# A change to a kernel

A Trainium2 kernel in raw Bass. Each change is traced through the code before it is run; then its result is given, and at the end why.

## The inputs

From the reference program:

~~~python
kernel_name = 'mk_adaln_d1_jaxref_r4_c97d4c'
~~~

The reference program's inputs, by name, type and shape:

~~~text
L0_attn_x: float32 [2, 2048, 256]
L0_attn_rms_mix_w: float32 [256]
L0_attn_rms_ffn_w: float32 [256]
L0_attn_Wg: float32 [256, 256]
L0_attn_bg: float32 [256]
L0_attn_Wv: float32 [256, 256]
L0_attn_bv: float32 [256]
L0_attn_Wd: float32 [256, 256]
L0_attn_bd: float32 [256]
L0_attn_W_gate: float32 [768, 256]
L0_attn_W_up: float32 [768, 256]
L0_attn_W_out: float32 [256, 768]
L0_ffn_router_w: float32 [256, 8]
L0_ffn_w1: float32 [8, 256, 704]
L0_ffn_v1: float32 [8, 256, 704]
L0_ffn_w2: float32 [8, 704, 256]
L0_ffn_bias: float32 [256]
L0_c: float32 [2, 256]
L0_wmod: float32 [256, 1536]
~~~

## The kernel

This version passes the check below. Parts that the changes do not touch are left out, as marked.

~~~python
from contextlib import ExitStack
import numpy as np
import concourse.bass as bass
from concourse import mybir
P = 128
B, S, D = 2, 2048, 256
T = B * S
KD = D // P
BLK = 512
TPB = BLK // P
NBLK = T // BLK
FA = 768
KFA = FA // P
E, F, TOPK = 8, 704, 2
# ... lines 15 to 17 left out
FH = F // 2
ROW = D + E + 1
REGION = T + P
ROWS = E * REGION + P
# ... lines 22 to 31 left out
C_ID, C_TRI, C_IOTA, C_OFF, C_TOK, C_PAD = 0, P, 2 * P, 2 * P + TPB * E, 2 * P + TPB * E + E, 2 * P + TPB * E + E + B * TPB
C_TILE = C_PAD + 1
C_BUF = C_TILE + 1
C_N = C_BUF + E
V_BIAS, V_MIX, V_FFN, V_N = 0, 3 * KD, 4 * KD, 5 * KD
TAB_EXPERT, TAB_ROW, TAB_SPLIT, TAB_LOAD, TAB_BEFORE, TAB_BUF, TAB_N = 0, 1, 2, 3, 4, 5, 6
M_S1, M_A1, M_S2, M_A2, M_GBB, M_N = 0, 1, 2, 3, 4, 5
def constants():
# ... lines 40 to 42 left out
    c[:, C_TRI:C_TRI + P] = p[:, None] < p[None, :]
    c[:, C_IOTA:C_IOTA + TPB * E] = np.tile(np.arange(E), TPB)
    c[:, C_OFF:C_OFF + E] = np.arange(E) * REGION
    for b in range(B):
        for i in range(TPB):
            c[:, C_TOK + b * TPB + i] = b * S + i * P + p
    c[:, C_PAD] = T + p
# ... lines 50 to 52 left out
class Block512:
    def __init__(self, n, turn=None):
        self.n, self.turn = n, turn
        self.par = n % 2
        self.v = n if turn is None else turn * 2 + n
        self.half = n // 2 if turn is None else turn + n // 2
    def near(self, d):
        return Block512(self.n + d, self.turn)
def ring_plan(banks):
    order = []
    for r in range(NBLK + 2):
        if r < NBLK:
            order += [("gvd", r, k) for k in range(3 * KD)]
        if r >= 2:
            order += [("out", r - 2, k) for k in range(2)]
        if 1 <= r <= NBLK:
            order += [("gu", r - 1, k) for k in range(2 * KFA)]
    return {u: (n % banks, order[n - banks] if n >= banks else None) for n, u in enumerate(order)}
def adaln_moe_kernel(nc, x, gvd_t, gu_t, out_t, vecs, cond_t, wmod, bias, router, w13, w2, consts, out):
    RING = 5
    ring = ring_plan(RING)
# ... lines 74 to 82 left out
    with ctx:
        def sem(name):
            return ctx.enter_context(nc.semaphore(name))
        raw = at("raw", [P, 2 * EXPW], F32, base)
        keep = ((C_N + B * 2 * D + P + E + ROW + 2) * 4 + 6 * 32 + 31) // 32 * 32
        top_at = nc.sbuf_usable_end // 32 * 32 - keep
        place[0] = top_at
        cn = at("cn", [P, C_N], F32)
        gates = at("gates", [P, B, 2, D], F32)
        tab = at("tab", [P, P], I32)
        counts_i = at("counts_i", [P, E], I32)
        pad_rows = at("pad_rows", [P, ROW], F32)
# ... lines 95 to 97 left out
        x_moe = at("x_moe", [P, SLOTS, ROW], F32)
# ... lines 99 to 107 left out
        gvd_raw = at("gvd_raw", [P, KD, 3 * D], F32)
# ... lines 109 to 114 left out
        hid_hi, hid_lo = (at(f"hid_{s}", [P, KFA, BLK], F32R) for s in ("hi", "lo"))
        gu_raw = at("gu_raw", [P, KD, 2 * FA], F32, hid_at)
        wmod_sb = at("wmod_sb", [P, KD, 6 * D], F32, hid_at + KD * 2 * FA * 4)
        out_raw = at("out_raw", [P, KFA * D], F32, base + KD * 3 * D * 4)
        assert hid_at + 2 * KD * 2 * FA * 4 <= place[0]
        xnT_hi, xnT_lo = (at(f"xnT_{s}", [P, KD, BLK], F32R) for s in ("hi", "lo"))
        xn2T_hi, xn2T_lo = (at(f"xn2T_{s}", [P, KD, BLK], F32R) for s in ("hi", "lo"))
        mod = at("mod", [P, B, M_N, D], F32)
# ... lines 123 to 126 left out
        g_raw = at("g_raw", [P, B * 2 * D], F32, place[0])
        xo_sb = at("xo_sb", [P, TPB, D], F32)
        xn_sb = at("xn_sb", [P, TPB, D], F32)
        sg_sb = at("sg_sb", [P, KD, BLK], F32)
        tv_sb = at("tv_sb", [P, KD, BLK], F32)
        dec_sb = at("dec_sb", [P, KD, BLK], F32)
        sig_sb = at("sig_sb", [P, 2, BLK], F32)
        gg_sb = at("gg_sb", [P, 2, BLK], F32)
        hf_sb = at("hf_sb", [P, 2, BLK], F32)
        rows = at("rows", [P, 2, TPB, ROW], F32)
        ct_rep = at("ct_rep", [P, KD * B, P], F32, place[0])
        hT_sb = at("hT_sb", [P, KD, BLK], F32)
        squares = at("squares", [P, TPB, D], F32)
        squares2 = at("squares2", [P, TPB, D], F32)
        vec = at("vec", [P, V_N], F32)
        rw_sb = at("rw_sb", [P, KD, E], F32)
        bias_row = at("bias_row", [P, D], F32)
        ct = at("ct", [P, KD, B], F32)
        ct_sig = at("ct_sig", [P, KD, B], F32)
        carry = at("carry", [P, B, KD], F32)
        tri = at("tri", [P, P], BF16)
# ... lines 148 to 183 left out
        tok_f = at("tok_f", [P, B, TPB], F32)
# ... lines 185 to 196 left out
        ident = cn[:, C_ID:C_ID + P]
        ps = ctx.enter_context(nc.psum_tensor("ps", [P, 8, BLK], F32))
        tp = [ps[:, RING, :], ps[:, RING + 1, :]]
        rt = ps[:, RING + 2, :]
        logits = rt[:, 0:TPB * E].rearrange("p (i e) -> p i e", e=E)
        ranks = rt[:, 64:64 + TPB * E].rearrange("p (i e) -> p i e", e=E)
# ... lines 203 to 215 stand in the diff
        xh, h_scaled, h_ready = sem("xh"), sem("h_scaled"), sem("h_ready")
        ssq_r, ms_r, rms_r, xn_r = sem("ssq_r"), sem("ms_r"), sem("rms_r"), sem("xn_r")
        xnT_t, xnT_h, xnT_l = sem("xnT_t"), sem("xnT_h"), sem("xnT_l")
        gvd_mm, gvd_act = sem("gvd_mm"), sem("gvd_act")
        xs_r, dec_r, scanned, carried = sem("xs_r"), sem("dec_r"), sem("scanned"), sem("carried")
        sT_t, xa_r = sem("sT_t"), sem("xa_r")
        ssq2_r, ms2_r, rms2_r, xn2_r = sem("ssq2_r"), sem("ms2_r"), sem("rms2_r"), sem("xn2_r")
        xn2T_t, xn2T_h, xn2T_l = sem("xn2T_t"), sem("xn2T_h"), sem("xn2T_l")
        gu_mm = sem("gu_mm")
        sig_r, gg_r, hf_r, hid_h, hid_l = (sem(n) for n in ("sig_r", "gg_r", "hf_r", "hid_h", "hid_l"))
        out_mm, xo_r = sem("out_mm"), sem("xo_r")
        x_again_in = sem("x_again_in")
        xg_r, x1_r = sem("xg_r"), sem("x1_r")
        bn2, aggr2, var_eps2, rstd2_r = sem("bn2"), sem("aggr2"), sem("var_eps2"), sem("rstd2_r")
        xh2, h2_scaled, h2_ready = sem("xh2"), sem("h2_scaled"), sem("h2_ready")
        base_r, base_out = sem("base_r"), sem("base_out")
        hT_t, hT_c = sem("hT_t"), sem("hT_c")
        logit_mm, z_r, exp_r, rank_mm = sem("logit_mm"), sem("z_r"), sem("exp_r"), sem("rank_mm")
        route, chosen_r, slots_r = sem("route"), sem("chosen_r"), sem("slots_r")
        scattered = [sem("scattered0"), sem("scattered1")]
        total_mm, tabs, tab_t, tab_ready = (sem(n) for n in ("total_mm", "tabs", "tab_t", "tab_ready"))
        TABS = 11
        slot_steps = sem("slot_steps")
        counted, pads_out = sem("counted"), sem("pads_out")
        we_hi, w13_lo, w2_lo, y_mm = sem("we_hi"), sem("w13_lo"), sem("w2_lo"), sem("y_mm")
        freed = {"gvd": (gvd_act, 3 * KD), "out": (xo_r, 2)}
        def bank(kind, q, k):
            return ps[:, ring[kind, q.n, k][0], :]
        def wait_bank(eng, kind, q, k):
# ... lines 245 to 248 left out
            lq = q.near(ln - q.n)
# ... lines 250 to 266 left out
        def split_w13_hi(act, e, buf, t=None):
# ... lines 268 to 271 left out
            for o, n in PIECES[:2]:
                act.activation(w_moe_hi[:, bass.ds(buf + o, n)], raw[:, bass.ds(buf + o, n)], ACT.Copy).then_inc(we_hi, 1)
        def split_w2_hi(act, e, buf, t=None):
            act.activation(w_moe_hi[:, bass.ds(buf + W13, W2)], raw[:, bass.ds(buf + W13, W2)], ACT.Copy).then_inc(we_hi, 1)
# ... lines 276 to 296 left out
            eng.tensor_tensor(hid_lo[:, m, :], hf_sb[:, m % 2, :], f32(hid_hi[:, m, :]), ALU.subtract).then_inc(hid_l, 1)
        def pad_experts(eng, experts):
            eng.wait_ge(counted, 1)
            for e in experts:
                n = eng.value_load(counts_i[0:1, e:e + 1], min_val=0, max_val=T)
# ... lines 302 to 310 stand in the diff
            for r in range(-1, 3):
                step(r, None)
            with stages.Fori(0, 2, 1) as turn:
                step(3, turn)
                step(4, turn)
            for r in range(7, NBLK + 3):
# ... lines 317 to 319 left out
        def _(sp):
            def load_x(q):
                if q.n >= 1:
                    sp.wait_ge(xh, q.v)
                sp.dma_start(x_sb[:], xf[bass.ds(q.half * BLK + q.par * S, BLK), :]
                             .rearrange("(i p) d -> p i d", p=P)).then_inc(x_in, 16)
            def load_x_again(q):
                if q.n >= 1:
# ... lines 328 to 341 stand in the diff
            def step(r, turn):
                q = Block512(r, turn)
                if 1 <= r + 1 < NBLK:
                    load_x(q.near(1))
                if r == 2:
# ... lines 347 to 349 left out
                if 2 <= r < NBLK + 2:
                    load_x_again(q.near(-2))
            body(step, sp)
            sp.wait_ge(out_mm, NBLK * 2)
# ... lines 354 to 357 left out
            sp.wait_ge(base_out, NBLK * 16)
            sp.wait_ge(pads_out, E * 16)
        @block.tensor
        def _(pe):
            def three(dst, a_hi, a_lo, b_hi, b_lo, first, last):
# ... lines 363 to 375 stand in the diff
                    if q.n >= 4:
                        pe.wait_ge(hT_c, (q.v - 4) * KD + c + 1)
                    elif q.n >= 2:
                        pe.wait_ge(xn2T_l, (q.v - 2) * KD + c + 1)
                    elif q.n >= 1:
                        pe.wait_ge(xnT_l, (q.v - 1) * KD + c + 1)
                    for i in range(TPB):
                        mm = pe.transpose(tp[c][:, i * P:(i + 1) * P], xn_sb[:, i, c * P:(c + 1) * P], ident)
                    mm.then_inc(xnT_t, 1)
            def gvd(q, units):
                for n in units:
                    kind, c = n % 3, n // 3
                    wait_bank(pe, "gvd", q, n)
                    if n == 0:
                        pe.wait_ge(xnT_l, (q.v + 1) * KD)
                    w = slice(kind * D + c * P, kind * D + (c + 1) * P)
                    for k in range(KD):
                        mm = three(bank("gvd", q, n), gvd_hi[:, k, w], gvd_lo[:, k, w],
                                   xnT_hi[:, k, :], xnT_lo[:, k, :], k == 0, k == KD - 1)
                    mm.then_inc(gvd_mm, 1)
            def state_transposes(q):
                pe.wait_ge(carried, (q.v + 1) * KD)
                for u in range(2):
                    if q.n + 1 < NBLK:
# ... lines 400 to 402 left out
                    for i in range(2):
                        for c in range(KD):
                            t = (2 * u + i) * P
                            mm = pe.transpose(tp[u][:, i * D + c * P:i * D + (c + 1) * P],
                                              sg_sb[:, c, t:t + P], ident)
                    mm.then_inc(sT_t, 1)
            def xn2_transposes(q):
                pe.wait_ge(xn2_r, q.v + 1)
                for c in range(KD):
                    pe.wait_ge(xa_r, q.v * 2 + c + 1)
                    for i in range(TPB):
                        mm = pe.transpose(tp[c][:, i * P:(i + 1) * P], xn_sb[:, i, c * P:(c + 1) * P], ident)
                    mm.then_inc(xn2T_t, 1)
            def gate_up(q, m):
                if m == 0:
                    pe.wait_ge(xn2T_l, (q.v + 1) * KD)
                for j in range(2):
                    n = 2 * m + j
                    wait_bank(pe, "gu", q, n)
                    w = slice(j * FA + m * P, j * FA + (m + 1) * P)
                    for k in range(KD):
                        mm = three(bank("gu", q, n), gu_hi[:, k, w], gu_lo[:, k, w],
                                   xn2T_hi[:, k, :], xn2T_lo[:, k, :], k == 0, k == KD - 1)
                    mm.then_inc(gu_mm, 1)
            def ffn_out(q, u):
# ... lines 428 to 430 left out
                for i in range(2):
                    t = slice((2 * u + i) * P, (2 * u + i + 1) * P)
                    for k in range(KFA):
                        mm = three(bank("out", q, u)[:, i * D:(i + 1) * D], hid_hi[:, k, t], hid_lo[:, k, t],
                                   out_hi[:, k, :], out_lo[:, k, :], k == 0, k == KFA - 1)
                mm.then_inc(out_mm, 1)
            def h2_transposes(q):
                pe.wait_ge(h2_ready, q.v + 1)
                for c in range(KD):
                    if q.n + 2 < NBLK:
# ... lines 441 to 443 left out
                    for i in range(TPB):
                        mm = pe.transpose(tp[c][:, i * P:(i + 1) * P], rows[:, q.par, i, c * P:(c + 1) * P], ident)
                    mm.then_inc(hT_t, 1)
            def router_logits(q):
                pe.wait_ge(hT_c, (q.v + 1) * KD)
                pe.wait_ge(slots_r, q.v + 1)
                for i in range(TPB):
                    for k in range(KD):
                        mm = pe.matmul(logits[:, i, :], hT_sb[:, k, i * P:(i + 1) * P], rw_sb[:, k, :],
                                       start=(k == 0), stop=(k == KD - 1))
                mm.then_inc(logit_mm, 1)
            def rank_tokens(q):
                pe.wait_ge(chosen_r, q.v + 1)
                for i in range(TPB):
                    pe.matmul(ranks[:, i, :], tri[:], chosen_b[:, i, :], start=True, stop=False)
                    for j in range(i):
                        pe.matmul(ranks[:, i, :], ones[:], chosen_b[:, j, :], start=False, stop=False)
                    mm = pe.matmul(ranks[:, i, :], ones[:], seen_b[:], start=False, stop=True)
                mm.then_inc(rank_mm, 1)
# ... lines 463 to 483 stand in the diff
                    ffn_out(adding, 0)
                if r + 1 < NBLK:
                    xn_transposes(q.near(1))
                if r >= 3:
# ... lines 488 to 493 stand in the diff
                    if m == 1 and 0 <= r < NBLK:
                        state_transposes(q)
                    if m == 4 and 0 <= r < NBLK:
# ... lines 497 to 503 stand in the diff
            pe.wait_ge(tabs, TABS)
# ... lines 505 to 520 stand in the diff
                i.then_inc(w_hi[0], 1)
            def split_gu_out():
                act.wait_ge(raw_in[1], 16)
                for k in range(KD):
                    act.activation(gu_raw[:, k, :], gu_raw[:, k, :], ACT.Identity,
                                   scale=vec[:, V_FFN + k:V_FFN + k + 1]).then_inc(gu_scaled, 1)
                for k in range(KD):
                    act.wait_ge(gu_scaled, k + 1)
                    i = act.activation(gu_hi[:, k, :], gu_raw[:, k, :], ACT.Copy)
                i.then_inc(w_hi[1], 1)
                act.wait_ge(raw_in[2], 16)
                act.activation(out_hi[:].rearrange("p k n -> p (k n)"), out_raw[:], ACT.Copy).then_inc(w_hi[2], 1)
# ... lines 533 to 541 left out
            def xn(q):
# ... lines 543 to 547 left out
                for i in range(TPB):
                    a = act.activation(xn_sb[:, i, :], h_sb[:, q.par, i, :], ACT.Copy, scale=rms[:, i:i + 1])
                a.then_inc(xn_r, 1)
            def store_base(q):
                act.wait_ge(base_r, q.v + 1)
                act.dma_start(out[bass.ds(q.half * BLK + q.par * S, BLK), :]
                              .rearrange("(i p) d -> p i d", p=P), x_again[:]).then_inc(base_out, 16)
            def xn_hi(q):
                for c in range(KD):
# ... lines 557 to 559 left out
                    act.activation(xnT_hi[:, c, :], tp[c], ACT.Copy).then_inc(xnT_h, 1)
            def gvd_activations(q, units):
                for n in units:
# ... lines 563 to 569 left out
                    act.activation(dst[:, c, :], bank("gvd", q, n), (ACT.Sigmoid, ACT.Tanh, ACT.Sigmoid)[kind],
                                   bias=vec[:, V_BIAS + kind * KD + c:V_BIAS + kind * KD + c + 1]).then_inc(gvd_act, 1)
# ... lines 572 to 575 left out
            def xn2(q):
                act.wait_ge(rms2_r, q.v + 1)
                act.wait_ge(xnT_t, (q.v + 2) * KD if q.n + 1 < NBLK else NBLK * KD)
                for i in range(TPB):
                    a = act.activation(xn_sb[:, i, :], xa_sb[:, q.par, i, :], ACT.Copy, scale=rms2[:, i:i + 1])
                a.then_inc(xn2_r, 1)
            def xn2_hi(q):
                for c in range(KD):
# ... lines 584 to 586 left out
                    act.activation(xn2T_hi[:, c, :], tp[c], ACT.Copy).then_inc(xn2T_h, 1)
            def gate_sigmoid(q, m):
# ... lines 589 to 591 left out
                act.activation(sig_sb[:, m % 2, :], bank("gu", q, 2 * m), ACT.Sigmoid).then_inc(sig_r, 1)
            def hidden_hi(q, m):
# ... lines 594 to 596 left out
                act.activation(hid_hi[:, m, :], hf_sb[:, m % 2, :], ACT.Copy).then_inc(hid_h, 1)
            def h2_copy(q):
                for c in range(KD):
# ... lines 600 to 602 left out
                    act.activation(hT_sb[:, c, :], tp[c], ACT.Copy).then_inc(hT_c, 1)
# ... lines 604 to 606 left out
            def step(r, turn):
                q = Block512(r, turn)
                nxt, routing, ffn = q.near(1), q.near(-3), q.near(-1)
                gvd_on, ffn_on = 0 <= r < NBLK, 1 <= r <= NBLK
# ... lines 611 to 614 left out
                if r == NBLK + 2:
                    act.wait_ge(out_mm, NBLK * 2)
# ... lines 617 to 624 left out
                if r == NBLK + 2:
                    split_w13_hi(act, 1, EXPW)
                    split_w2_hi(act, 1, EXPW)
                if r >= 3:
                    router_exp(routing)
                if r + 1 < NBLK:
                    front(nxt)
                if gvd_on:
# ... lines 633 to 643 stand in the diff
                        gate_sigmoid(ffn, m)
                    if m == 1 and gvd_on:
                        middle(q)
                    if ffn_on and m >= 1:
                        hidden_hi(ffn, m - 1)
# ... lines 649 to 657 left out
        def _(v):
# ... lines 659 to 666 left out
            v.memset(ones_f[:], 1.0)
            v.memset(minus_half[:], -0.5)
            v.memset(eps_ln[:], EPS_LN)
            v.memset(eps_rms[:], EPS_RMS)
            v.memset(carry[:], 0.0)
# ... lines 672 to 682 stand in the diff
            v.tensor_copy(ct_rep[:], ct_sig[:].rearrange("p k b -> p (k b)").unsqueeze(2).to_broadcast([P, KD * B, P]))\
                .then_inc(cond_rep, 1)
            def first_rows(b):
# ... lines 686 to 708 stand in the diff
            def split_gvd():
                v.wait_ge(w_hi[0], 1)
                for k in range(KD):
                    i = v.scalar_tensor_tensor(gvd_lo[:, k, :], gvd_raw[:, k, :], vec[:, V_MIX + k:V_MIX + k + 1],
                                               f32(gvd_hi[:, k, :]), ALU.mult, ALU.subtract)
                i.then_inc(w_lo[0], 1)
            def layer_norm_stats(q, x, stats, mv, bn, aggr):
                for i in range(TPB):
                    v.bn_stats(stats[:, i, :], x[:, i, :]).then_inc(bn, 1)
                v.wait_ge(bn, (q.v + 1) * TPB)
                v.memset(turn_mark[:], 0.0)
# ... lines 720 to 728 stand in the diff
                a.then_inc(xh, 1)
            def front_scale(q):
                v.wait_ge(rstd_r, q.v + 1)
                v.wait_ge(xh, q.v + 1)
                for i in range(TPB):
                    a = v.scalar_tensor_tensor(h_sb[:, q.par, i, :], h_sb[:, q.par, i, :], rstd[:, i:i + 1],
                                               mod[:, q.par, M_S1, :], ALU.mult, ALU.add)
# ... lines 736 to 740 left out
            def scan(q, c):
                v.wait_ge(gvd_act, q.v * 3 * KD + 3 * c + 3)
                v.tensor_scalar(dec_sb[:, c, :], dec_sb[:, c, :], 0.998, 0.001, ALU.mult, ALU.add).then_inc(dec_r, 1)
# ... lines 744 to 747 left out
                v.tensor_tensor_scan(sg_sb[:, c, :], dec_sb[:, c, :], tv_sb[:, c, :], carry[:, q.par, c:c + 1],
                                     ALU.mult, ALU.add).then_inc(scanned, 1)
            def keep_last(q):
                for c in range(KD):
                    v.wait_ge(scanned, q.v * KD + c + 1)
                    v.tensor_copy(carry[:, q.par, c:c + 1], sg_sb[:, c, BLK - 1:BLK]).then_inc(carried, 1)
            def add_state(q):
                for u in range(2):
                    v.wait_ge(sT_t, q.v * 2 + u + 1)
                    t = slice(2 * u, 2 * u + 2)
                    v.tensor_tensor(xa_sb[:, q.par, t, :], tp[u].rearrange("p (i d) -> p i d", d=D),
                                    h_sb[:, q.par, t, :], ALU.add).then_inc(xa_r, 1)
# ... lines 760 to 763 left out
            def hidden(q, m):
                v.wait_ge(sig_r, q.v * KFA + m + 1)
                v.tensor_tensor(gg_sb[:, m % 2, :], bank("gu", q, 2 * m), sig_sb[:, m % 2, :], ALU.mult).then_inc(gg_r, 1)
# ... lines 767 to 770 left out
                v.tensor_tensor(hf_sb[:, m % 2, :], bank("gu", q, 2 * m + 1), gg_sb[:, m % 2, :], ALU.mult).then_inc(hf_r, 1)
            def add_ffn(q, u):
# ... lines 773 to 775 left out
                t = slice(2 * u, 2 * u + 2)
                v.tensor_tensor(xo_sb[:, t, :], bank("out", q, u).rearrange("p (i d) -> p i d", d=D),
                                xa_sb[:, q.par, t, :], ALU.add).then_inc(xo_r, 1)
            def gate_xo(q):
                v.wait_ge(xo_r, (q.v + 1) * 2)
                v.tensor_tensor(xo_sb[:], xo_sb[:], gates[:, q.par, 0, :].unsqueeze(1).to_broadcast([P, TPB, D]),
                                ALU.mult).then_inc(xg_r, 1)
            def norm2_centre(q):
                v.wait_ge(x1_r, q.v + 1)
                layer_norm_stats(q, x_again, stats2, mv2, bn2, aggr2)
                v.wait_ge(scattered[q.par], q.half * 32 * TPB + 16)
                for i in range(TPB):
                    a = v.scalar_tensor_tensor(rows[:, q.par, i, 0:D], x_again[:, i, :], mv2[:, i, 0:1],
                                               mod[:, q.par, M_A2, :], ALU.subtract, ALU.mult)
                a.then_inc(xh2, 1)
            def norm2_scale(q):
                v.wait_ge(rstd2_r, q.v + 1)
                v.wait_ge(xh2, q.v + 1)
                for i in range(TPB):
                    a = v.scalar_tensor_tensor(rows[:, q.par, i, 0:D], rows[:, q.par, i, 0:D], rstd2[:, i:i + 1],
                                               mod[:, q.par, M_S2, :], ALU.mult, ALU.add)
# ... lines 797 to 803 left out
            def top2(q):
                link = chain(route, q.v * ROUTE + 1)
                v.wait_ge(exp_r, q.v + 1)
                link(v.tensor_reduce(mx[:], ee[:], AX.X, ALU.add))
                link(v.reciprocal(mx[:], mx[:]))
                link(v.tensor_tensor(pp[:], ee[:], mx[:].unsqueeze(2).to_broadcast([P, TPB, E]), ALU.mult))
                v.tensor_copy(rows[:, q.par, :, D + E], tok_f[:, q.par, :])
# ... lines 811 to 813 left out
                v.tensor_scalar(tok_f[:, q.par, :], tok_f[:, q.par, :], float(BLK), None, ALU.add)
# ... lines 815 to 818 left out
                iota = cn[:, C_IOTA:C_IOTA + TPB * E].rearrange("p (i e) -> p i e", e=E)
                for k in range(2):
                    link(v.tensor_tensor(hot[:, k], iota, top_f[:, :, k:k + 1].to_broadcast([P, TPB, E]), ALU.is_equal))
                link(v.tensor_tensor(chosen[:], hot[:, 0], hot[:, 1], ALU.add))
                link(v.tensor_copy(chosen_b[:], chosen[:]))
                v.tensor_tensor(rows[:, q.par, :, D:D + E], chosen[:], pp[:], ALU.mult).then_inc(chosen_r, 1)
            SLOT = 5
            def slots(q):
                v.wait_ge(rank_mm, q.v + 1)
                link = chain(slot_steps, q.v * SLOT)
                link(v.tensor_tensor(pos[:], ranks, cn[:, C_OFF:C_OFF + E].unsqueeze(1).to_broadcast([P, TPB, E]), ALU.add))
                for k in range(2):
                    i = v.tensor_tensor(pos_k[:, k], pos[:], hot[:, k], ALU.mult)
                link(i)
                link(v.tensor_reduce(slot_f[:], pos_k[:], AX.X, ALU.add))
                v.wait_ge(scattered[q.par], q.half * 32 * TPB + 16)
                v.tensor_copy(slot_i[:, q.par], slot_f[:])
                link(v.tensor_reduce(seen_add[:], chosen[:].rearrange("p i e -> p e i"), AX.X, ALU.add))
                link(v.tensor_tensor(seen[:], seen[:], seen_add[:], ALU.add))
                v.tensor_copy(seen_b[:], seen[:]).then_inc(slots_r, 1)
            def step(r, turn):
# ... lines 840 to 845 stand in the diff
                if r == 0:
                    v.wait_ge(mod_rows, 2)
                if r + 1 < NBLK:
                    front_centre(nxt)
                if r == NBLK + 2:
                    split_w13_lo(v, 0, 0)
                if r + 1 < NBLK:
                    front_scale(nxt)
# ... lines 854 to 858 left out
                    top2(routing)
                if gvd_on:
                    scan(q, 1)
                    keep_last(q)
                if add_on:
# ... lines 864 to 871 stand in the diff
                    slots(routing)
                if add_on:
                    add_ffn(adding, 1)
# ... lines 875 to 880 stand in the diff
                    gate_rows()
                if ffn_on:
                    hidden(ffn, 1)
                if add_on:
# ... lines 885 to 903 left out
            link(v.tensor_scalar(tiles_f[:], counts[:], 1.0, float(P - 1), ALU.max, ALU.add))
# ... lines 905 to 907 left out
            v.tensor_tensor_scan(tiles_end[:], ones_f[:], tiles_f[:], 0.0, ALU.mult, ALU.add)
            link(v.tensor_scalar(step_e[:], tiles_f[:], -float(P), float(REGION), ALU.mult, ALU.add))
            v.tensor_scalar(meets[:], tiles_end[:], cn[:, C_TILE:C_TILE + 1], None, ALU.is_equal)
            link(v.tensor_scalar(passed[:], tiles_end[:], cn[:, C_TILE:C_TILE + 1], None, ALU.is_le))
            v.tensor_reduce(tcol2[:, TAB_EXPERT:TAB_EXPERT + 1], passed[:, 0:E - 1], AX.X, ALU.add)
            v.scalar_tensor_tensor(to_split[:], cn[:, C_IOTA:C_IOTA + E], 2.0, meets[:], ALU.add, ALU.mult)
            v.scalar_tensor_tensor(to_load[:], cn[:, C_IOTA:C_IOTA + E], 4.0, meets[:], ALU.add, ALU.mult)
            v.tensor_tensor(load_to[:], cn[:, C_BUF:C_BUF + E], meets[:], ALU.mult)
            link(v.tensor_tensor(jump[:], passed[:], step_e[:], ALU.mult))
            v.tensor_reduce(tcol2[:, TAB_SPLIT:TAB_SPLIT + 1], to_split[:, 0:E - 2], AX.X, ALU.add)
            v.tensor_reduce(tcol2[:, TAB_LOAD:TAB_LOAD + 1], to_load[:, 0:E - 4], AX.X, ALU.add)
            v.tensor_reduce(tcol2[:, TAB_BUF:TAB_BUF + 1], load_to[:, 0:E - 4], AX.X, ALU.add)
            link(v.tensor_reduce(tcol[:, 1:2], jump[:], AX.X, ALU.add))
            v.tensor_scalar(tcol2[:, TAB_BEFORE:TAB_BEFORE + 1], tcol2[:, TAB_LOAD:TAB_LOAD + 1], -1.0, 0.0, ALU.add, ALU.max)
            link(v.scalar_tensor_tensor(tcol[:, 1:2], cn[:, C_TILE:C_TILE + 1], float(P), tcol[:, 1:2],
                                        ALU.mult, ALU.add))
            link(v.tensor_scalar(tcol2[:, TAB_ROW:TAB_ROW + 1], tcol[:, 1:2], float(E * REGION), None, ALU.min))
# ... lines 925 to 928 left out
        def _(g):
            def power(dst, src):
                return g.tensor_tensor(dst[:], src[:], minus_half[:], ALU.pow)
            def row(b, m):
                return mod[:, b, m, :].unsqueeze(1).to_broadcast([P, TPB, D])
            def front(q):
                g.wait_ge(aggr, (q.v + 1) * TPB)
                g.tensor_tensor(ve[:], mv[:, :, 1], eps_ln[:], ALU.add).then_inc(var_eps, 1)
                g.wait_ge(var_eps, q.v + 1)
                power(rstd, ve).then_inc(rstd_r, 1)
            def rms1(q):
                g.wait_ge(ssq_r, q.v + 1)
                g.tensor_tensor(ms[:], ssq[:], eps_rms[:], ALU.add).then_inc(ms_r, 1)
                g.wait_ge(ms_r, q.v + 1)
                power(rms, ms).then_inc(rms_r, 1)
            def rms_2(q):
                g.wait_ge(ssq2_r, q.v + 1)
                g.tensor_tensor(ms2[:], ssq2[:], eps_rms[:], ALU.add).then_inc(ms2_r, 1)
# ... lines 947 to 955 left out
            def gated_value(q, c):
                g.wait_ge(gvd_act, q.v * 3 * KD + 3 * c + 2)
                g.tensor_tensor(tv_sb[:, c, :], sg_sb[:, c, :], tv_sb[:, c, :], ALU.mult).then_inc(xs_r, 1)
            def residual(q):
                g.wait_ge(xg_r, q.v + 1)
                g.wait_ge(x_again_in, (q.v + 1) * 16)
                g.tensor_tensor(x_again[:], x_again[:], xo_sb[:], ALU.add).then_inc(x1_r, 1)
            def norm2(q):
                g.wait_ge(aggr2, (q.v + 1) * TPB)
                g.tensor_tensor(ve2[:], mv2[:, :, 1], eps_ln[:], ALU.add).then_inc(var_eps2, 1)
                g.wait_ge(var_eps2, q.v + 1)
                power(rstd2, ve2).then_inc(rstd2_r, 1)
            def result_base(q):
                g.wait_ge(xh2, q.v + 1)
                g.wait_ge(x1_r, q.v + 1)
                g.tensor_tensor(x_again[:], x_again[:], row(q.par, M_GBB), ALU.add).then_inc(base_r, 1)
            def scatter(q, tiles_of):
                if 0 in tiles_of:
                    g.wait_ge(slots_r, q.v + 2)
                    mark(g)
                for i in tiles_of:
                    for k in range(2):
# ... lines 978 to 983 stand in the diff
                gvd_on, add_on, ffn_on, route_on = 0 <= r < NBLK, 2 <= r < NBLK + 2, 1 <= r <= NBLK, r >= 3
                if r + 1 < NBLK:
                    front(nxt)
                if gvd_on:
# ... lines 988 to 993 stand in the diff
                    split_gu()
                if r == NBLK + 2:
                    for e in range(2):
                        split_w2_lo(g, e, e * EXPW)
# ... lines 998 to 1011 left out
                if route_on:
                    scatter(routing, [2])
                if ffn_on:
                    hidden_lo(g, ffn, 3)
# ... lines 1016 to 1031 stand in the diff
        hidT_t, hidT_h, hidT_l, y_r = (sem(n) for n in ("hidT_t", "hidT_h", "hidT_l", "y_r"))
        gate_steps, gates_r, y_sum, added = sem("gate_steps"), sem("gates_r"), sem("y_sum"), sem("added")
        PS_Y, PS_HT, PS_XT = 4, 5, 7
        y_ps, xT_ps = ps[:, PS_Y, 0:D], ps[:, PS_XT, 0:KD * P]
        hidT_ps = ps[:, PS_HT:PS_HT + 2, :].rearrange("p a n -> p (a n)")[:, 0:KF * P]
        class Tile:
# ... lines 1038 to 1041 left out
            def near(self, d):
                return Tile(self.n + d, self.turn)
# ... lines 1044 to 1062 left out
        def _(sp):
            def load_rows(t):
                row = entry(sp, TAB_ROW, t, E * REGION)
# ... lines 1066 to 1068 left out
                sp.dma_start(x_moe[:, t.slot, :], routed[bass.ds(row, P), :]).then_inc(rows_in[t.slot], 16)
# ... lines 1070 to 1074 left out
            for b in range(2):
                sp.wait_ge(scattered[b], NBLK // 2 * 32 * TPB + 16)
# ... lines 1077 to 1087 left out
        def _(pe):
# ... lines 1089 to 1092 left out
            def x_transposes(t):
# ... lines 1094 to 1096 left out
                for k in range(KD):
                    mm = pe.transpose(xT_ps[:, k * P:(k + 1) * P], x_moe[:, t.slot, k * P:(k + 1) * P], ident)
                mm.then_inc(xT_t, 1)
            def first_products(t, e):
                pe.wait_ge(w13_lo, e + 1)
                pe.wait_ge(xT_l, t.v + 1)
                for n in range(4):
# ... lines 1104 to 1107 left out
                    for k in range(KD):
                        w = bass.ds((e & 1) * EXPW + (k * 2 * F + n * FH), FH)
                        mm = three(ps[:, n, 0:FH], xT_moe_hi[:, t.par, k, :], xT_moe_lo[:, t.par, k, :],
                                   w_moe_hi[:, w], w_moe_lo[:, w], k == 0, k == KD - 1)
                    if n % 2:
                        mm.then_inc((a_mm, b_mm)[n // 2], 1)
            def hid_transposes(t):
# ... lines 1115 to 1117 left out
                for k in range(KF):
                    mm = pe.transpose(hidT_ps[:, k * P:(k + 1) * P], hid_moe[:, k * P:(k + 1) * P], ident)
                mm.then_inc(hidT_t, 1)
# ... lines 1121 to 1132 left out
            def first(t):
# ... lines 1134 to 1136 left out
                x_transposes(t.near(1))
                pe.reg_mov(kept, e)
            def step(t):
                e = entry(pe, TAB_EXPERT, t, E - 1)
                hid_transposes(t.near(-1))
                first_products(t, e)
                x_transposes(t.near(1))
                second_product(t.near(-1), pe.snap(kept, min_val=0, max_val=E - 1))
# ... lines 1145 to 1150 left out
        def _(act):
            def xT_split(t):
# ... lines 1153 to 1155 left out
                act.activation(xT_moe_hi[:, t.par].rearrange("p k n -> p (k n)"), xT_ps, ACT.Copy).then_inc(xT_h, 1)
            def gelu(t):
# ... lines 1158 to 1160 left out
                act.activation(gelu_moe[:], ps[:, 0:2, 0:FH], ACT.Gelu).then_inc(gelu_r, 1)
            def hidT_split(t):
# ... lines 1163 to 1165 left out
                act.activation(hidT_hi[:].rearrange("p k n -> p (k n)"), hidT_ps, ACT.Copy).then_inc(hidT_h, 1)
# ... lines 1167 to 1169 left out
            def step(t):
                if t.n >= 2:
                    e_before = to_be_split(act, t.near(-1))
# ... lines 1173 to 1175 left out
                xT_split(t.near(1))
                if t.n >= 2:
                    split_behind(act, e_before, t.near(-1), split_w2_hi)
# ... lines 1179 to 1183 left out
        def _(v):
            def take_gates(t):
# ... lines 1186 to 1191 left out
                v.tensor_tensor(g[:, 2:3], g[:, 0:1], g[:, 1:2], ALU.mult).then_inc(gate_steps, 1)
# ... lines 1193 to 1201 left out
            def multiply(t):
# ... lines 1203 to 1206 left out
                v.tensor_tensor(hid_moe[:, F:KF * P], ps[:, 3, FH - F_LAST:FH], gelu_moe[:, 1, FH - F_LAST:FH], ALU.mult)
                v.tensor_tensor(hid_moe[:, 0:F].rearrange("p (h n) -> p h n", h=2), ps[:, 2:4, 0:FH], gelu_moe[:],
                                ALU.mult).then_inc(hid_r, 1)
# ... lines 1210 to 1242 left out
        def _(g):
            def add_rows(t):
# ... lines 1245 to 1251 left out
                g.indirect_dma_start(out, bass.IndirectOffsetOnAxis(ap=tok_moe[:, t.slot, :], axis=0),
                                     y_moe[:, t.slot, 0, :], None,
                                     compute_op=ALU.add).then_inc(added, 16)
# ... lines 1255 to 1287 left out
~~~

## The check

Each version is built for the chip and then run in the instruction-level simulator with its race detector on. The run must end, and the outputs must be finite and agree with the reference within bounds. A version can fail by a data race, a semaphore race, a deadlock, NaN or inf, wrong values, a read of memory that it has not written, or a refusal by the build. The simulator fills memory that was never written with NaN and refuses most reads of bytes that still belong to an earlier tile. The race detector takes semaphore waits and drains, with what follows from them, as order. Queue order serves between TensorE's matmuls and transposes, except in the row-tile case below; on another engine it does not order a compute instruction's write after an earlier compute instruction's read, whatever the distance. It also counts as data races, when nothing orders them, two engines on one PSUM bank and 32-partition quadrant, reads included; two matmuls from different row tiles of one tiling mode into one bank and quadrant; and two Pool instructions in which different Q7 cores both read or both write the same 16 partitions, the cores being counted from each operand's start partition. A wait on an engine's compute instruction covers its earlier compute instructions. Most reads of SBUF or PSUM bytes last written under another tensor's name are refused, padding included.

## Change 1, to the kernel above

~~~diff
--- before.py
+++ after.py
@@ -203,13 +203,14 @@
         total = rt[:, 128:128 + E]
         routed = nc.dram_tensor("routed", [ROWS, ROW], F32, kind="Internal").ap()
         xf = x.rearrange("b s d -> (b s) d")
-        consts_in, mod_in, raw_in = sem("consts_in"), sem("mod_in"), [sem(f"raw_in{n}") for n in range(3)]
-        small_ready = sem("small_ready")
+        consts_in, cond_in, raw_in = sem("consts_in"), sem("cond_in"), [sem(f"raw_in{n}") for n in range(3)]
+        wmod_in = [sem(f"wmod_in{n}") for n in range(3)]
+        late_copied, late_added = sem("late_copied"), sem("late_added")
+        small_ready, vec_in = sem("small_ready"), sem("vec_in")
         cond_sig, cond_act, cond_rep = sem("cond_sig"), sem("cond_act"), sem("cond_rep")
         mod_mm, mod_rows = sem("mod_mm"), sem("mod_rows")
         w_hi, w_lo = ([sem(f"{n}_{part}") for n in ("gvd_w", "gu_w", "out_w")] for part in ("hi", "lo"))
         gu_scaled = sem("gu_scaled")
-        rows_copied = sem("rows_copied")
         raw_loaded, LOAD = sem("raw_loaded"), 16 * (2 + P // F_LAST)
         x_in = sem("x_in")
         bn, aggr, var_eps, rstd_r = sem("bn"), sem("aggr"), sem("var_eps"), sem("rstd_r")
@@ -302,9 +303,9 @@
                 eng.dma_start(routed[bass.ds(n + e * REGION, P), :], pad_rows[:]).then_inc(pads_out, 16)
         def mark(g):
             g.tensor_tensor(g_mark[:], cn[:, 0:1], cn[:, 0:1], ALU.add)
-        MOD_UNITS = [(0, 0), (1, 0), (0, 1), (0, 2), (1, 1), (1, 2)]
         def mod_ps(b, n):
-            return ps[:, 3 * b + n // 2, (n % 2) * D:(n % 2 + 1) * D]
+            bank = 3 * b if n < 2 else RING + 2
+            return ps[:, bank, (n % 2) * D:(n % 2 + 1) * D]
         def f32(ap):
             return ap.bitcast(F32)
         def body(step, stages):
@@ -328,14 +329,19 @@
                     sp.wait_ge(base_out, q.v * 16)
                 sp.dma_start(x_again[:], xf[bass.ds(q.half * BLK + q.par * S, BLK), :]
                              .rearrange("(i p) d -> p i d", p=P)).then_inc(x_again_in, 16)
-            sp.dma_start(ct[:], cond_t).then_inc(mod_in, 16)
-            sp.dma_start(wmod_sb[:], wmod.rearrange("(k p) n -> p k n", p=P)).then_inc(mod_in, 16)
+            def load_wmod(n):
+                w = slice(n * BLK, (n + 1) * BLK)
+                sp.dma_start(wmod_sb[:, :, w], wmod[:, w].rearrange("(k p) n -> p k n", p=P)).then_inc(wmod_in[n], 16)
+            sp.dma_start(ct[:], cond_t).then_inc(cond_in, 16)
+            load_wmod(0)
+            load_x(Block512(0))
+            sp.dma_start(vec[:], vecs).then_inc(vec_in, 16)
+            sp.dma_start(gvd_raw[:], gvd_t.rearrange("(k p) n -> p k n", p=P)).then_inc(raw_in[0], 16)
             sp.dma_start(cn[:], consts).then_inc(consts_in, 16)
-            sp.dma_start(vec[:], vecs).then_inc(consts_in, 16)
+            sp.dma_start(rw_sb[:], router).then_inc(consts_in, 16)
             sp.dma_start(bias_row[:], bias.partition_broadcast(P)).then_inc(consts_in, 16)
-            sp.dma_start(rw_sb[:], router).then_inc(consts_in, 16)
-            load_x(Block512(0))
-            sp.dma_start(gvd_raw[:], gvd_t.rearrange("(k p) n -> p k n", p=P)).then_inc(raw_in[0], 16)
+            load_wmod(1)
+            load_wmod(2)
             sp.dma_start(gu_raw[:], gu_t.rearrange("(k p) n -> p k n", p=P)).then_inc(raw_in[1], 16)
             sp.dma_start(out_raw[:].rearrange("p (k n) -> p k n", k=KFA),
                          out_t.rearrange("(k p) n -> p k n", p=P)).then_inc(raw_in[2], 16)
@@ -363,13 +369,24 @@
                 pe.matmul(dst, a_hi, b_hi, start=first, stop=False)
                 pe.matmul(dst, a_lo, b_hi, start=False, stop=False)
                 return pe.matmul(dst, a_hi, b_lo, start=False, stop=last)
-            pe.wait_ge(mod_in, 32)
-            pe.wait_ge(cond_rep, 1)
-            for b, n in MOD_UNITS:
+            def modulation(b, n):
                 for k in range(KD):
-                    mm = pe.matmul(ps[:, 3 * b + n, :], ct_rep[:, k * B + b, :],
+                    mm = pe.matmul(ps[:, 3 * b if n == 0 else RING + 2, :], ct_rep[:, k * B + b, :],
                                    wmod_sb[:, k, n * BLK:(n + 1) * BLK], start=(k == 0), stop=(k == KD - 1))
                 mm.then_inc(mod_mm, 1)
+            def late_modulation(u):
+                if u == 0:
+                    pe.wait_ge(wmod_in[1], 16)
+                    pe.wait_ge(wmod_in[2], 16)
+                if u in (1, 2):
+                    pe.wait_ge(late_copied, u)
+                if u == 3:
+                    pe.wait_ge(late_added, 1)
+                modulation(u % 2, 1 + u // 2)
+            pe.wait_ge(cond_rep, 1)
+            pe.wait_ge(wmod_in[0], 16)
+            for b in range(B):
+                modulation(b, 0)
             def xn_transposes(q):
                 pe.wait_ge(xn_r, q.v + 1)
                 for c in range(KD):
@@ -463,21 +480,23 @@
             def step(r, turn):
                 q = Block512(r, turn)
                 routing, adding, ffn = q.near(-3), q.near(-2), q.near(-1)
-                if r == -1:
-                    pe.wait_ge(mod_rows, 3)
-                    pe.wait_ge(rows_copied, 1)
                 if r == 0:
+                    pe.wait_ge(mod_rows, 2)
                     pe.wait_ge(w_lo[0], 1)
-                if 0 <= r < NBLK:
+                if 0 <= r < NBLK and r != 1:
                     gvd(q, [0, 1])
                 if r >= 3:
                     h2_transposes(routing)
-                if 0 <= r < NBLK:
+                if 0 <= r < NBLK and r != 1:
                     gvd(q, [2, 3])
                 if r >= 3:
                     router_logits(routing)
-                if 0 <= r < NBLK:
+                if 0 <= r < NBLK and r != 1:
                     gvd(q, [4, 5])
+                if r == 1:
+                    gvd(q, [5])
+                if r == 0:
+                    late_modulation(0)
                 if 2 <= r < NBLK + 2:
                     if r == 2:
                         pe.wait_ge(w_lo[2], 1)
@@ -488,6 +507,11 @@
                     rank_tokens(routing)
                 if 2 <= r < NBLK + 2:
                     ffn_out(adding, 1)
+                if r == 0:
+                    late_modulation(1)
+                    late_modulation(2)
+                    gvd(q.near(1), range(5))
+                    late_modulation(3)
                 if r == 1:
                     pe.wait_ge(w_lo[1], 1)
                 for m in range(KFA):
@@ -497,7 +521,7 @@
                         xn2_transposes(q)
                     if 1 <= r <= NBLK:
                         gate_up(ffn, m)
-            pe.wait_ge(consts_in, 64)
+            pe.wait_ge(consts_in, 48)
             body(step, pe)
             pe.wait_ge(slots_r, NBLK + 1)
             pe.matmul(total, ones[:], seen_b[:], start=True, stop=True).then_inc(total_mm, 1)
@@ -505,16 +529,14 @@
             pe.transpose(tp[0][0:TAB_N, 0:P], tcol2[:], ident).then_inc(tab_t, 1)
         @block.scalar
         def _(act):
-            act.wait_ge(mod_in, 32)
+            act.wait_ge(cond_in, 16)
             act.activation(ct_sig[:], ct[:], ACT.Sigmoid).then_inc(cond_sig, 1)
-            def copy_rows():
-                act.wait_ge(mod_mm, 5)
-                for b in range(B):
-                    act.activation(g_raw[:, (2 * b) * D:(2 * b + 1) * D], mod_ps(b, 2), ACT.Copy)
-                    i = act.activation(mod[:, b, M_S2, :], mod_ps(b, 3), ACT.Copy)
-                i.then_inc(rows_copied, 1)
+            def copy_rows(b):
+                act.wait_ge(mod_mm, 3 + b)
+                act.activation(g_raw[:, (2 * b) * D:(2 * b + 1) * D], mod_ps(b, 2), ACT.Copy)
+                act.activation(mod[:, b, M_S2, :], mod_ps(b, 3), ACT.Copy).then_inc(late_copied, 1)
             def split_gvd():
-                act.wait_ge(consts_in, 64)
+                act.wait_ge(vec_in, 16)
                 act.wait_ge(raw_in[0], 16)
                 for k in range(KD):
                     i = act.activation(gvd_hi[:, k, :], gvd_raw[:, k, :], ACT.Identity, scale=vec[:, V_MIX + k:V_MIX + k + 1])
@@ -633,11 +655,12 @@
                     gvd_activations(q, [3, 4, 5])
                 if r + 1 < NBLK:
                     xn(nxt)
-                if r == -1:
-                    copy_rows()
+                if r == 0:
+                    copy_rows(0)
                 if r + 1 < NBLK:
                     xn_hi(nxt)
-                if r == -1:
+                if r == 0:
+                    copy_rows(1)
                     split_gu_out()
                 for m in range(KFA):
                     if ffn_on:
@@ -672,11 +695,12 @@
             v.memset(seen[:], 0.0)
             v.memset(seen_b[:], 0.0).then_inc(slots_r, 1)
             v.memset(pad_rows[:], 0.0).then_inc(small_ready, 1)
-            v.wait_ge(consts_in, 64)
-            v.tensor_copy(tri[:], cn[:, C_TRI:C_TRI + P])
-            v.tensor_copy(tok_f[:].rearrange("p b i -> p (b i)"), cn[:, C_TOK:C_TOK + B * TPB]).then_inc(small_ready, 1)
-            v.wait_ge(small_ready, 2)
-            v.tensor_copy(pad_rows[:, ROW - 1:ROW], cn[:, C_PAD:C_PAD + 1]).then_inc(small_ready, 1)
+            def small_constants():
+                v.wait_ge(consts_in, 48)
+                v.tensor_copy(tri[:], cn[:, C_TRI:C_TRI + P])
+                v.tensor_copy(tok_f[:].rearrange("p b i -> p (b i)"), cn[:, C_TOK:C_TOK + B * TPB]).then_inc(small_ready, 1)
+                v.wait_ge(small_ready, 2)
+                v.tensor_copy(pad_rows[:, ROW - 1:ROW], cn[:, C_PAD:C_PAD + 1]).then_inc(small_ready, 1)
             v.wait_ge(cond_sig, 1)
             v.tensor_tensor(ct_sig[:], ct[:], ct_sig[:], ALU.mult).then_inc(cond_act, 1)
             v.wait_ge(cond_act, 1)
@@ -686,23 +710,21 @@
                 v.wait_ge(mod_mm, b + 1)
                 v.tensor_copy(mod[:, b, M_S1, :], mod_ps(b, 0))
                 v.tensor_scalar(mod[:, b, M_A1, :], mod_ps(b, 1), 1.0, None, ALU.add).then_inc(mod_rows, 1)
-            def last_rows():
-                v.wait_ge(mod_mm, 6)
-                for b in range(B):
-                    v.tensor_scalar(mod[:, b, M_A2, :], mod_ps(b, 4), 1.0, None, ALU.add)
-                    i = v.tensor_copy(g_raw[:, (2 * b + 1) * D:(2 * b + 2) * D], mod_ps(b, 5))
-                i.then_inc(mod_rows, 1)
+            def last_rows(b):
+                v.wait_ge(mod_mm, 5 + b)
+                v.tensor_scalar(mod[:, b, M_A2, :], mod_ps(b, 4), 1.0, None, ALU.add)
+                v.tensor_copy(g_raw[:, (2 * b + 1) * D:(2 * b + 2) * D], mod_ps(b, 5)).then_inc(late_added, 1)
             def gate_rows():
                 gf = gates[:].rearrange("p b g d -> p (b g d)")
-                v.wait_ge(rows_copied, 1)
-                v.wait_ge(mod_rows, 3)
+                v.wait_ge(late_copied, 2)
+                v.wait_ge(late_added, 2)
                 v.scalar_tensor_tensor(gf, g_raw[:], -1.0, g_raw[:], ALU.mult, ALU.max).then_inc(mod_rows, 1)
                 v.tensor_scalar(g_raw[:], g_raw[:], 0.0, 2.0, ALU.is_ge, ALU.mult).then_inc(mod_rows, 1)
+                v.wait_ge(mod_rows, 4)
+                v.tensor_scalar(gf, gf, 0.25, None, ALU.max).then_inc(mod_rows, 1)
                 v.wait_ge(mod_rows, 5)
-                v.tensor_scalar(gf, gf, 0.25, None, ALU.max).then_inc(mod_rows, 1)
+                v.scalar_tensor_tensor(gf, g_raw[:], -1.0, gf, ALU.add, ALU.mult).then_inc(mod_rows, 1)
                 v.wait_ge(mod_rows, 6)
-                v.scalar_tensor_tensor(gf, g_raw[:], -1.0, gf, ALU.add, ALU.mult).then_inc(mod_rows, 1)
-                v.wait_ge(mod_rows, 7)
                 for b in range(B):
                     i = v.tensor_tensor(mod[:, b, M_GBB, :], gates[:, b, 1, :], bias_row[:], ALU.mult)
                 i.then_inc(mod_rows, 1)
@@ -720,9 +742,10 @@
                 for i in range(TPB):
                     v.bn_aggr(mv[:, i, :], stats[:, i, :]).then_inc(aggr, 1)
                 v.wait_ge(aggr, (q.v + 1) * TPB)
-            def front_centre(q):
+            def front_stats(q):
                 v.wait_ge(x_in, (q.v + 1) * 16)
                 layer_norm_stats(q, x_sb, stats, mv, bn, aggr)
+            def front_centre(q):
                 for i in range(TPB):
                     a = v.scalar_tensor_tensor(h_sb[:, q.par, i, :], x_sb[:, i, :], mv[:, i, 0:1],
                                                mod[:, q.par, M_A1, :], ALU.subtract, ALU.mult)
@@ -840,6 +863,8 @@
                 q = Block512(r, turn)
                 nxt, routing, adding, ffn = q.near(1), q.near(-3), q.near(-2), q.near(-1)
                 gvd_on, add_on, ffn_on, route_on = 0 <= r < NBLK, 2 <= r < NBLK + 2, 1 <= r <= NBLK, r >= 3
+                if r + 1 < NBLK:
+                    front_stats(nxt)
                 if r == -1:
                     first_rows(0)
                     v.wait_ge(mod_rows, 1)
@@ -864,8 +889,8 @@
                     add_ffn(adding, 0)
                 if r == -1:
                     first_rows(1)
-                    last_rows()
                     split_gvd()
+                    small_constants()
                 if r + 1 < NBLK:
                     xn_lo(nxt)
                 if route_on:
@@ -875,6 +900,9 @@
                     gate_xo(adding)
                 if ffn_on:
                     hidden(ffn, 0)
+                if r == 0:
+                    last_rows(0)
+                    last_rows(1)
                 if gvd_on:
                     add_state(q)
                 if r == 0:
@@ -978,6 +1006,10 @@
                         g.indirect_dma_start(routed, bass.IndirectOffsetOnAxis(ap=slot_i[:, q.par, k, i:i + 1], axis=0),
                                              rows[:, q.par, i, :], None)\
                             .then_inc(scattered[q.par], 16)
+            def pads():
+                g.wait_ge(small_ready, 3)
+                g.dma_start(routed[E * REGION:ROWS, :], pad_rows[:]).then_inc(scattered[0], 16)
+                g.dma_start(out[T:T + P, :], pad_rows[:, 0:D]).then_inc(scattered[1], 16)
             def step(r, turn):
                 q = Block512(r, turn)
                 nxt, routing, adding, ffn = q.near(1), q.near(-3), q.near(-2), q.near(-1)
@@ -988,6 +1020,8 @@
                     gated_value(q, 0)
                 if r + 1 < NBLK:
                     rms1(nxt)
+                if r == -1:
+                    pads()
                 if gvd_on:
                     gated_value(q, 1)
                 if r == 0:
@@ -1016,16 +1050,13 @@
                 if r == 1:
                     split_out()
                 if r == 2:
-                    g.wait_ge(mod_rows, 8)
+                    g.wait_ge(mod_rows, 7)
                 if add_on:
                     result_base(adding)
                 if ffn_on:
                     hidden_lo(g, ffn, 4)
                 if route_on:
                     scatter(routing, [3])
-            g.wait_ge(small_ready, 3)
-            g.dma_start(routed[E * REGION:ROWS, :], pad_rows[:]).then_inc(scattered[0], 16)
-            g.dma_start(out[T:T + P, :], pad_rows[:, 0:D]).then_inc(scattered[1], 16)
             body(step, g)
         rows_in = [sem(f"rows_in{n}") for n in range(SLOTS)]
         xT_t, xT_h, xT_l, a_mm, b_mm, gelu_r, hid_r = (sem(n) for n in ("xT_t", "xT_h", "xT_l", "a_mm", "b_mm", "gelu_r", "hid_r"))
~~~

### Trace

1. Hunks in diff order.
   - Semaphores: `mod_in` and `rows_copied` go. `cond_in`, `wmod_in[0..2]`, `late_copied`, `late_added` and `vec_in` come.
   - `mod_ps`: n<2 is in bank 3b, the rest in bank 7 (`RING + 2`).
   - SP: `wmod_sb` is loaded in three 512-column slices; `vec` moves to `vec_in`; `consts_in` totals 48.
   - PE preamble: `modulation(b, 0)` goes to banks 0 and 3, and `late_modulation` is defined.
   - PE step: the r=-1 waits go, and r=0 waits `mod_rows` 2. `late_modulation(0..3)` run at r=0, gvd(1, 0..4) moves into r=0, and gvd(1, 5) stays in r=1.
   - ACT: `copy_rows(b)` moves to r=0 and waits `mod_mm` 3+b; `split_gu_out` moves to r=0.
   - DVE: `small_constants` moves after `split_gvd`; `last_rows(b)` moves to r=0; `gate_rows` has new counts; `front_stats` is split from `front_centre`.
   - Pool: `pads` moves into r=-1, and the wait on `mod_rows` becomes 7.

2. Input semaphores. `consts_in` receives cn, rw_sb and bias_row, so 3*16 = 48, and PE and DVE wait 48. `vec` has its own semaphore: ACT `split_gvd` waits `vec_in` 16. DVE `split_gvd` reads `vec` after `w_hi[0]`, which ACT raises after that wait. Does anything read `bias_row` unwaited? It is read in `gate_rows` at r=0, and DVE waited `consts_in` 48 in `small_constants` at r=-1. Each `wmod_in[n]` belongs to one DMA and is waited at its full 16, which the Trainium skill's DMA page gives as the meaning of landed data. `ct`: ACT waits `cond_in`, and DVE reads it after `cond_sig`.

3. Early modulation. (0,0) fills bank 0 and (1,0) bank 3, giving `mod_mm` 1 and 2. `first_rows(b)` waits b+1 and reads `mod_ps(b,0)` and `mod_ps(b,1)`, the halves of bank 3b. Could gvd(0,0) in bank 0 or gvd(0,3) in bank 3 hit those reads? PE waits `mod_rows` 2 at r=0, and each `first_rows` increments once on its last instruction. Does the removed r=-1 wait leave something open? xn_transposes(0) writes banks 5 and 6, and the modulation no longer uses bank 5. Closed.

4. Bank 7 handover.
   - u=0: (0,1), `mod_mm` 3. ACT `copy_rows(0)` waits 3, reads both halves, and increments `late_copied` to 1 on the second read.
   - u=1: waits `late_copied` 1; (1,1), `mod_mm` 4. `copy_rows(1)` gives `late_copied` 2.
   - u=2: waits 2; (0,2), `mod_mm` 5. DVE `last_rows(0)` gives `late_added` 1.
   - u=3: waits `late_added` 1; (1,2), `mod_mm` 6. `last_rows(1)` gives `late_added` 2.
   
   Columns: n=1 covers wmod 512..1023, rows 2 and 3, which the old `mod_ps(b, 2)` and `(b, 3)` named; n=2 covers rows 4 and 5. Engines never share bank 7. The next writer is `router_logits(0)` at r=3, behind `hT_c`. That descends through `h2_ready` from DVE norm2 work at r=2, which is after `last_rows(1)` on DVE.

5. Ring with RING = 5. Indices: gvd(0,0..5) are 0..5, in banks 0,1,2,3,4,0; gvd(1,0..5) are 6..11, in banks 1,2,3,4,0,1. gvd(1,0..4) follow gvd(0,1..5), so they need `gvd_act` 2..6, all raised by ACT in step 0 before `xn`. gvd(1,5) follows gvd(1,0), whose activation is in ACT step 1; it is issued at r=1, so there is no self-block. Between them PE writes only bank 7 and tp, since `gate_up` starts at r=1. Issue order equals ring order. `xnT_l` is waited at (1+1)*2 = 4 in unit 0, and xn_transposes(1) is already issued by then.

6. Deadlock walk at r=0.
   - PE: gvd(0,0..5), late 0, xn_transposes(1), late 1, late 2, gvd(1,0..4), late 3, then the m loop.
   - ACT: gvd activations, xn(1), copy_rows(0), xn_hi(1), copy_rows(1), split_gu_out, m loop.
   - DVE: front of block 1, scans, xn_lo(1), last_rows(0), last_rows(1), add_state(0), gate_rows.
   
   xn(1) precedes copy_rows(0) on ACT, and late 0 precedes xn_transposes(1) on PE, so neither needs the other's later work. copy_rows(1) needs late 1, which needs only copy_rows(0). gvd(1,0) needs xn_lo(1), which precedes last_rows. last_rows(1) needs late 3, whose needs are gvd(1,0..4), already met, and last_rows(0). add_state(0) needs state transposes after late 3, and `carried` is raised before. No cycle.

7. Pool and `split_gu_out`. Pool runs `split_gu` after gated_value(0,1), and it now depends on ACT's later split. Could ACT wait for Pool work behind it? xn_hi(1) and the copies need nothing from Pool after rms1(1), and that is ahead of `split_gu`. ACT `middle(0)` comes after `split_gu_out` on ACT. Its inputs `raw_in[1]` and `raw_in[2]` come from DMAs that SP issues before its body. PE needs `w_lo[1]` only at r=1.

8. Pads. Pool waits `small_ready` 3 after rms1(0). DVE reaches `small_constants` after front, first_rows(1) and split_gvd; these need Pool front(0), which is ahead of pads, `mod_mm` 2, and ACT's `w_hi[0]`. Counts: memset 1, tok_f copy 2, wait 2, pad column 3. Both DMAs still increment `scattered` once each before any scatter, so the +16 terms hold. `tri` precedes the tok_f copy on DVE, so `chosen_r` covers it for PE. `tok_f` is covered by the wait on 2.

9. Longer lives of overlaid buffers. `wmod_sb` sits at hid_at + 12288 and takes 12288 bytes; `gu_raw` takes the 12288 below, so ACT's in-place scaling does not touch it. The hid buffers are 12288 bytes each. Their writes at r=1 follow `gu_mm`, from matmuls PE issues after late 3; the Trainium skill's TensorE page says matmuls complete in program order. `ct_rep` shares bytes with `hT_sb`, which is first written by `h2_copy` at r=3 behind `hT_t`. `g_raw` shares `xo_sb`, first written by `add_ffn` at r=2, after DVE's `gate_rows` and its waits. The raw expert load near SP's `r == 2` has omitted lines, so its waits cannot be checked here.

10. `gate_rows`. It waits `late_copied` 2 and `late_added` 2, so all four D-wide slices in `g_raw` are ready; ACT and DVE write disjoint columns. `mod_rows` runs 2 from first_rows, then 3, 4, wait 4, 5, wait 5, 6, wait 6, 7. Pool waits 7 before M_GBB. The pair that reads and then rewrites `g_raw` keeps its text, operands and neighbours; only its ready waits are new. M_S2 from ACT reaches DVE through `late_copied` 2, and M_A2 through `late_added` 2, both before norm2 at r=2.

11. `front_stats`. For r≥1 nothing stands between it and its old place. At r=-1 it needs only `x_in` 16; the SP load has no wait. At r=0, mv is rewritten after the `xh` wait in front_scale(0), and Pool's mv read is behind `rstd_r`. load_x(1) waits `xh` 1, raised after both stats and centring have read `x_sb`. M_A1 for block 0 is behind `mod_rows` 1, and for block 1 behind 2.

12. Weighing. No count, bank or order came out wrong. The semaphore total grows by five. The riskiest new access is the fourfold reuse of bank 7 between PE, ACT and DVE, closed by `pe.wait_ge(late_copied, u)` and `pe.wait_ge(late_added, 1)`. Next is gvd(1, 0..4) pulled into step 0, closed by leaving unit 5 to r=1. The remaining doubt is in omitted lines. The forecast is a pass.

Verdict before the run: it passes the check (chance of passing: 90 in 100).

### Result

The version passed the check. It also gave the right result on a Trainium2 chip.

## Why change 1 passed

A near version deadlocked:

~~~text
DeadlockException: Deadlock detected!
simulate(): machine quiescent with 33 timeline(s) still parked — deadlock:
  core 0 I-179: parked on SemWait { wait: SyncWait { sync_type: semaphore, id: 129, ant_name: Some("xh"), wait_mode: sem_ge_imm, wait_value: Some(2), wait_reg: None }, receive_overhead_ns: 0 }
  core 0 I-2103: parked on SemWait { wait: SyncWait { sync_type: semaphore, id: 131, ant_name: Some("h_ready"), wait_mode: sem_ge_imm, wait_value: Some(1), wait_reg: None }, receive_overhead_ns: 8 }
[cut]
~~~

From that version to this one (the hunks that bear on the fault; 5 others are left out):

~~~diff
--- before.py
+++ after.py
@@ -1007,4 +1007,8 @@
                                              rows[:, q.par, i, :], None)\
                             .then_inc(scattered[q.par], 16)
+            def pads():
+                g.wait_ge(small_ready, 3)
+                g.dma_start(routed[E * REGION:ROWS, :], pad_rows[:]).then_inc(scattered[0], 16)
+                g.dma_start(out[T:T + P, :], pad_rows[:, 0:D]).then_inc(scattered[1], 16)
             def step(r, turn):
                 q = Block512(r, turn)
@@ -1017,4 +1021,6 @@
                 if r + 1 < NBLK:
                     rms1(nxt)
+                if r == -1:
+                    pads()
                 if gvd_on:
                     gated_value(q, 1)
@@ -1052,7 +1058,4 @@
                 if route_on:
                     scatter(routing, [3])
-            g.wait_ge(small_ready, 3)
-            g.dma_start(routed[E * REGION:ROWS, :], pad_rows[:]).then_inc(scattered[0], 16)
-            g.dma_start(out[T:T + P, :], pad_rows[:, 0:D]).then_inc(scattered[1], 16)
             body(step, g)
         rows_in = [sem(f"rows_in{n}") for n in range(SLOTS)]
~~~

The easiest place to break was Pool's wait for the pad rows. `small_constants` now runs on Vector after `front_scale(nxt)`, `first_rows(1)` and `split_gvd()` of step -1. It makes the last increment of `small_ready`, to 3. `front_scale` itself begins with `v.wait_ge(rstd_r, q.v + 1)`, and `rstd_r` is raised by Pool in `front`.

In the near version Pool had `g.wait_ge(small_ready, 3)` before `body(step, g)`. Pool could not reach `front(0)`, so `rstd_r` stayed 0, Vector stopped in `front_scale(0)`, and `small_ready` never reached 3. The message fits: `xh` had reached 1 from `front_centre(0)`, which needs no Pool work, so the wait for 2 is likely SP's `load_x` for block 2. The wait for `h_ready` 1 is likely a reader of the rows that `front_scale(0)` should have finished. The Pool and Vector waits are not in the part shown.

Here `pads()` stands in step -1 after `front(nxt)` and `rms1(nxt)`, so `rstd_r` is raised first. It still precedes every scatter, so `scattered[q.par]` keeps its +16. The rule comes from the code: each engine meets its waits in queue order, and two queues must not each stand at a wait for an increment that the other holds behind its own wait. The `vec_in` split does not bear on this cycle.

The trace in hindsight. The forecast was right. Step 8 decided it: it set `pads` after `rms1(0)` and named Pool's `front(0)` as what Vector needs before `small_constants`, which is the near version's cycle. Recounted: `small_ready` 1, 2, 3; `consts_in` 48; `mod_rows` 2 to 7; net five semaphores. Step 10 closed the back-to-back read and rewrite of `g_raw` because it "keeps its text, operands and neighbours", which is no proof; the simulator run settles it for the checker. Steps 4, 7 and 9 leaned on left-out lines (where `h2_ready` is raised, ACT's `middle`, the expert load near SP's `r == 2`), and the pass settles those for this check. The correct chip result is one more observation, not a proof of order.

To carry over. When constant set-up on one engine moves behind that engine's first cross-engine wait, check every other queue that waits for the set-up before its own body: its wait must come after the increments that the first engine needs.
